# Placement of the ScalarE copies that split the node table into bf16 parts, relative to the weight split, the degree square root and the fast branch

A Trainium2 kernel in raw Bass, reviewed for correctness before it was run.

## The reference

~~~python
import numpy as np
import jax
import jax.numpy as jnp
def _softmax(x, axis=-1):
    return jax.nn.softmax(x, axis=axis)
def _gelu(x):
    return jax.nn.gelu(x, approximate=True)
def _silu(x):
    return jax.nn.silu(x)
def _sigmoid(x):
    return jax.nn.sigmoid(x)
def _layernorm(x, axis=-1, eps=1e-05):
    m = jnp.mean(x, axis=axis, keepdims=True)
    v = jnp.var(x, axis=axis, keepdims=True)
    return (x - m) / jnp.sqrt(v + eps)
def _scatter_add(tgt, idx, src, axis=0):
    return tgt.at[idx].add(src)
def _segment_sum(src, seg, n):
    return jax.ops.segment_sum(src, seg, n)
kernel_name = 'mk_gnn_resnorm_d2_gnn_r32_5f3256'
def setup_inputs(seed: int=0):
    np.random.seed(seed)
    _w = jnp.asarray
    def _rec_inputs():
        import jax
        import jax.numpy as jnp
        _gk = jax.random.key(seed)
        x = -0.0003713 + 1 * jax.random.normal(jax.random.fold_in(_gk, 1), (3125, 128), jnp.float32)
        _s = jax.random.randint(jax.random.fold_in(_gk, 2), (50000,), 0, 3125, jnp.int32)
        _d = jax.random.randint(jax.random.fold_in(_gk, 3), (50000,), 0, 3125, jnp.int32)
        _loop = jnp.arange(3125, dtype=jnp.int32)
        src = jnp.concatenate([_s, _d, _loop])
        dst = jnp.concatenate([_d, _s, _loop])
        _o = jnp.argsort(dst, stable=True)
        src = src[_o]
        dst = dst[_o]
        edge_attr_32 = 0.000312547 + 1.00004 * jax.random.normal(jax.random.fold_in(_gk, 11), (103125, 32), jnp.float32)
        edge_weight = jax.random.uniform(jax.random.fold_in(_gk, 13), (103125,), jnp.float32, 0.0, 1)
        return (x, src, dst, edge_attr_32, edge_weight)
    x, src, dst, edge_attr_32, edge_weight = _rec_inputs()
    def _L0_gnn_setup():
        import jax, jax.numpy as jnp
        import numpy as np
        N = 3125
        E = 15625
        C_IN = 128
        C_OUT = 128
        C_EDGE = 32
        MESSAGE_STEPS = 2
        def _xavier(key, fan_in, fan_out):
            limit = float(np.sqrt(6.0 / (fan_in + fan_out)))
            return jax.random.uniform(key, (fan_in, fan_out), jnp.float32, -limit, limit)
        key = jax.random.key(seed)
        k = jax.random.split(key, 6)
        x = jax.random.normal(k[0], (N, C_IN), jnp.float32)
        edge_index = jax.random.randint(k[1], (2, E), 0, N, jnp.int64)
        edge_attr = jax.random.normal(k[2], (E, C_EDGE), jnp.float32)
        We1 = _xavier(k[3], 2 * C_IN + C_EDGE, C_OUT)
        be1 = jnp.zeros((C_OUT,), jnp.float32)
        We2 = _xavier(k[4], C_OUT, C_OUT)
        be2 = jnp.zeros((C_OUT,), jnp.float32)
        bias = jnp.zeros((C_OUT,), jnp.float32)
        return {'x': x, 'edge_index': edge_index, 'edge_attr': edge_attr, 'We1': We1, 'be1': be1, 'We2': We2, 'be2': be2, 'bias': bias}
    _L0_gnn_all = _L0_gnn_setup()
    _L0_gnn_in = {k: v for k, v in _L0_gnn_all.items() if k in ('We1', 'be1', 'We2', 'be2', 'bias')}
    del _L0_gnn_all
    def _L1_gnn_setup():
        import jax, jax.numpy as jnp
        import numpy as np
        N_NODES = 3125
        N_EDGES = 100000
        D = 128
        def gcn_conv(x, weight, bias, edge_index, edge_weight):
            n = x.shape[0]
            src, dst = (edge_index[0], edge_index[1])
            loop = jnp.arange(n, dtype=src.dtype)
            src = jnp.concatenate([src, loop])
            dst = jnp.concatenate([dst, loop])
            ew = jnp.concatenate([edge_weight, jnp.ones((n,), dtype=edge_weight.dtype)])
            deg = jax.ops.segment_sum(ew, dst, num_segments=n)
            dinv = jnp.where(deg > 0, jax.lax.rsqrt(jnp.where(deg > 0, deg, 1.0)), 0.0)
            norm = dinv[src] * ew * dinv[dst]
            h = x @ weight.T
            msg = h[src] * norm[:, None]
            out = jax.ops.segment_sum(msg, dst, num_segments=n)
            return out + bias
        key = jax.random.key(seed)
        k1, k2, k3, k4, k5 = jax.random.split(key, 5)
        x = jax.random.normal(k1, (N_NODES, D), dtype=jnp.float32)
        weight = jax.random.normal(k2, (D, D), dtype=jnp.float32) * (1.0 / np.sqrt(D))
        bias = jax.random.normal(k3, (D,), dtype=jnp.float32) * 0.01
        edge_weight = jax.random.uniform(k4, (N_EDGES,), dtype=jnp.float32)
        edge_index = jax.random.randint(k5, (2, N_EDGES), 0, N_NODES, dtype=jnp.int64 if jax.config.jax_enable_x64 else jnp.int32)
        return {'x': x, 'weight': weight, 'bias': bias, 'edge_weight': edge_weight, 'edge_index': edge_index}
    _L1_gnn_all = _L1_gnn_setup()
    _L1_gnn_in = {k: v for k, v in _L1_gnn_all.items() if k in ('weight', 'bias')}
    del _L1_gnn_all
    return {'x': x, 'src': src, 'dst': dst, 'edge_attr_32': edge_attr_32, 'edge_weight': edge_weight, 'L0_gnn_We1': _L0_gnn_in['We1'], 'L0_gnn_be1': _L0_gnn_in['be1'], 'L0_gnn_We2': _L0_gnn_in['We2'], 'L0_gnn_be2': _L0_gnn_in['be2'], 'L0_gnn_bias': _L0_gnn_in['bias'], 'L1_gnn_weight': _L1_gnn_in['weight'], 'L1_gnn_bias': _L1_gnn_in['bias']}
def reference(x, src, dst, edge_attr_32, edge_weight, L0_gnn_We1, L0_gnn_be1, L0_gnn_We2, L0_gnn_be2, L0_gnn_bias, L1_gnn_weight, L1_gnn_bias):
    import jax
    import jax.numpy as jnp
    def _L0_gnn_ref(x, edge_index, edge_attr, We1, be1, We2, be2, bias):
        import jax, jax.numpy as jnp
        import numpy as np
        N = 3125
        E = 15625
        C_IN = 128
        C_OUT = 128
        C_EDGE = 32
        MESSAGE_STEPS = 2
        def _xavier(key, fan_in, fan_out):
            limit = float(np.sqrt(6.0 / (fan_in + fan_out)))
            return jax.random.uniform(key, (fan_in, fan_out), jnp.float32, -limit, limit)
        ei = edge_index[0]
        ej = edge_index[1]
        h = x
        for _ in range(MESSAGE_STEPS):
            h_i = h[ei]
            h_j = h[ej]
            edge_input = jnp.concatenate([h_i, h_j, edge_attr], axis=-1)
            m_ij = jax.nn.relu(edge_input @ We1 + be1) @ We2 + be2
            m = jax.ops.segment_sum(m_ij, ej, num_segments=N)
            h = h + m
        return h + bias
    def _L1_gnn_ref(x, weight, bias, edge_weight, edge_index):
        import jax, jax.numpy as jnp
        import numpy as np
        N_NODES = 3125
        N_EDGES = 100000
        D = 128
        def gcn_conv(x, weight, bias, edge_index, edge_weight):
            n = x.shape[0]
            src, dst = (edge_index[0], edge_index[1])
            loop = jnp.arange(n, dtype=src.dtype)
            src = jnp.concatenate([src, loop])
            dst = jnp.concatenate([dst, loop])
            ew = jnp.concatenate([edge_weight, jnp.ones((n,), dtype=edge_weight.dtype)])
            deg = jax.ops.segment_sum(ew, dst, num_segments=n)
            dinv = jnp.where(deg > 0, jax.lax.rsqrt(jnp.where(deg > 0, deg, 1.0)), 0.0)
            norm = dinv[src] * ew * dinv[dst]
            h = x @ weight.T
            msg = h[src] * norm[:, None]
            out = jax.ops.segment_sum(msg, dst, num_segments=n)
            return out + bias
        h = gcn_conv(x, weight, bias, edge_index, edge_weight)
        h = jax.nn.relu(h)
        h = h + x
        return h
    edge_index = jnp.stack([src, dst])
    x = _layernorm(x + _L0_gnn_ref(x, edge_index, edge_attr_32, L0_gnn_We1, L0_gnn_be1, L0_gnn_We2, L0_gnn_be2, L0_gnn_bias), axis=-1)
    x = _layernorm(x + _L1_gnn_ref(x, L1_gnn_weight, L1_gnn_bias, edge_weight, edge_index), axis=-1)
    return x
_drawn_inputs = setup_inputs
def setup_inputs(seed=0):
    import zlib
    import numpy as np
    out = dict(_drawn_inputs(seed))
    spreads = {'L0_gnn_be1': (0.0, 0.1), 'L0_gnn_be2': (0.0, 0.1), 'L0_gnn_bias': (0.0, 2.0)}
    factors = {'edge_weight': 21.334, 'L1_gnn_bias': 8.0}
    for name, (base, spread) in spreads.items():
        noise = np.random.default_rng([zlib.crc32(name.encode()), seed]).standard_normal(out[name].shape)
        drawn = base * np.exp(spread * noise) if base else spread * noise
        out[name] = jnp.asarray(drawn.astype(out[name].dtype))
    for name, factor in factors.items():
        out[name] = (out[name] * factor).astype(out[name].dtype)
    return out
~~~

## The kernel before

This version deadlocked:

~~~text
DeadlockException: Deadlock detected!
simulate(): machine quiescent with 19 timeline(s) still parked — deadlock:
  core 0 I-106: parked on SemWait { wait: SyncWait { sync_type: semaphore, id: 154, ant_name: Some("w_kept"), wait_mode: sem_ge_imm, wait_value: Some(3), wait_reg: None }, receive_overhead_ns: 0 }
  core 0 I-1168: parked on SemWait { wait: SyncWait { sync_type: semaphore, id: 131, ant_name: Some("idx_in0"), wait_mode: sem_ge_imm, wait_value: Some(32), wait_reg: None }, receive_overhead_ns: 8 }
  core 0 I-2700: parked on SemWait { wait: SyncWait { sync_type: semaphore, id: 144, ant_name: Some("oht_made"), wait_mode: sem_ge_imm, wait_value: Some(1), wait_reg: None }, receive_overhead_ns: 12 }
  core 0 I-6096: parked on SemWait { wait: SyncWait { sync_type: semaphore, id: 161, ant_name: Some("part_left"), wait_mode: sem_ge_imm, wait_value: Some(1), wait_reg: None }, receive_overhead_ns: 8 }
  core 0 I-6098: parked on DeviceAcquire { device: Engine { engine: Activation, component: WAIT_STAGE }, role: OTHER, parts: DeviceParts { mask: 65535, mode: 0 } }
  core 0 I-6100: parked on DeviceAcquire { device: Engine { engine: Activation, component: WAIT_STAGE }, role: OTHER, parts: DeviceParts { mask: 65535, mode: 0 } }
  core 0 I-6102: parked on DeviceAcquire { device: Engine { engine: Activation, component: WAIT_STAGE }, role: OTHER, parts: DeviceParts { mask: 65535, mode: 0 } }
[cut]
~~~

Parts that the change does not touch are left out, as marked.

~~~python
import concourse.bass as bass
from concourse import mybir
from contextlib import ExitStack
P = 128
NODES = 3125
EDGES = 103125
CE = 32
TILES = 26
NPAD = TILES * P
CH = 8
HALF = CH // 2
GE = CH * P
NG = -(-EDGES // GE)
PAIRS = (NG - 1) // 2
W = 64
CW = 8
HI = -(-NODES // P)
MID = HI * P // 2
BATCHES = (NG - 5) // 4
OWN_AT = CH - 1
PARTS4 = [(0, 6), (6, 6), (12, 6), (18, 7)]
KEYS = HI * CW
NWIN = -(-NODES // W)
OFF = 8191
BLK = 2 * P
NBLK = NPAD // BLK
EPS = 1e-5
TURN = "EPPEPEP" * 2
SIZE = {"E": 2, "P": 1}
def groups_in(items):
    return sum(SIZE[kind] for kind in items)
TG = groups_in(TURN)
TURNS = NG // TG
E_TURN, P_TURN = TURN.count("E"), TURN.count("P")
E_LAST = E_TURN * TURNS
P_LAST = P_TURN * TURNS
E_LAG, P_LAG = 3, 2
DIRECT = 1
QUADS = [(q, min(4, TILES - q)) for q in range(0, TILES, 4)]
PIECES = [(t, min(7, TILES - t)) for t in range(0, TILES, 7)]
OUT_ACT = [t for t in range(1, 20, 2)]
OUT_DVE = [t for t in range(TILES) if t not in OUT_ACT]
OUTS = [(0, 1), (1, 1), (2, 2)] + QUADS[1:]
FULL = NODES // P
REST = NODES - FULL * P
def build(nc, xT, src_g, src_em, src_row, dst_row, dst_em, w_em, eaT, We1, be1, We2, be2, bias0, W1T, bias1,
          out, p_dram, q_dram, z_dram, base_dram, span_dram, cbase_dram):
    f32, bf16, f16, i32 = mybir.dt.float32, mybir.dt.bfloat16, mybir.dt.float16, mybir.dt.int32
    ALU, ACT, AX = mybir.AluOpType, mybir.ActivationFunctionType, mybir.AxisListType
    ctx = ExitStack()
    with ctx:
        def sb(name, shape, dt=f32):
            return ctx.enter_context(nc.sbuf_tensor(name, shape, dt))
        def sem(name):
            return ctx.enter_context(nc.semaphore(name))
# ... lines 56 to 72 left out
        cw = sb("cw", [4, NPAD])
        node_a = sb("node_a", [P, TILES, P])
        node_b = sb("node_b", [P, TILES, P])
        x1 = sb("x1", [P, TILES, P])
# ... lines 77 to 120 left out
        khot = [khots[:, s, :, :] for s in range(2)]
        adj = sb("adj", [P, HI, 2 * CH * CW])
        part = sb("part", [P, 2 * CH * CW])
        partT = sb("partT", [2 * CH * CW, P])
# ... lines 125 to 137 left out
        flat = [hT, xTs]
        blocks = [adj[:, :, :], node_a[:, 0:HI, :]]
        p_part = [a[:, 0:HI * P // 2] for a in (x1[:, :, :].rearrange("p t f -> p (t f)"),
                                                x1[:, :, :].rearrange("p t f -> p (t f)")[:, HI * P // 2:],
                                                adj[:, :, :].rearrange("p t k -> p (t k)"))]
        p_part = [a.bitcast(bf16).rearrange("p (t f) -> p t f", t=HI) for a in p_part]
        shot = [a.rearrange("p t f -> p (t f)").bitcast(bf16).rearrange("p (t j e) -> p t j e", j=4, e=P)
                for a in (node_a[:, 0:12, :], node_a[:, 12:26, :])]
        numbers = khots[:, :, :, :].rearrange("p s c k -> p (s c k)").bitcast(f16).rearrange("p (t e) -> p t e", t=HI)
        rest = node_b
        sbc = gatq[:, 0:4, :].bitcast(i32)
        low = [flat[s][:, 0:CH * 3 * P // 2].bitcast(bf16).rearrange("p (c j k) -> p c j k", c=CH, j=3)
# ... lines 150 to 162 left out
        ps = ctx.enter_context(nc.psum_tensor("ps", [P, 8, 512], f32))
# ... lines 164 to 174 left out
        grp_in = sem("grp_in")
        x_in = [sem(f"x_in{i}") for i in range(len(PIECES))]
        xs_in = sem("xs_in")
        wpq_in = sem("wpq_in")
# ... lines 179 to 220 left out
        own_copied = sem("own_copied")
        part_cut = sem("part_cut")
        part_left = sem("part_left")
        ehot_made = sem("ehot_made")
        low_made = sem("low_made")
# ... lines 226 to 284 left out
        USES = [PAIRS + 1, PAIRS]
        TAILS = [3 * USES[0] + 2, 3 * USES[1] + 2]
# ... lines 287 to 311 left out
        def turns(eng, step):
            def turn(i):
                for at, kind in enumerate(TURN):
                    step(i, at, i * TG + groups_in(TURN[:at]),
                         i * TURN.count(kind) + TURN[:at].count(kind))
# ... lines 317 to 326 left out
        def place(kind, n):
            return [a for a, k in enumerate(TURN) if k == kind][n]
        def used3(i, at):
            r = TURN[:at].count("P")
            return 2 * (PAIRS + (1 if r % 2 == 0 else 0)) + i * (P_TURN // 2) + r // 2 + 1
        LAST_USE = 2 * (PAIRS + 1) + P_LAST // 2 + 1
        @block.sync
        def _(sp):
            sp.dma_start(dgrp, dst_row.rearrange("(g c p) -> g c p", c=CH, p=P)).then_inc(grp_in, 16)
            sp.dma_start(wpq[:, :, :], We1[0:2 * P, :].rearrange("(a f) n -> f a n", a=2)).then_inc(wpq_in, 16)
            for i in range(0, len(PIECES), 2):
                cols = slice(PIECES[i][0] * P, min(sum(PIECES[i]) * P, NODES))
                sp.dma_start(hT[:, cols], xT[:, cols]).then_inc(x_in[i], 16)
            sp.dma_start(be1_bc[:, :], be1.rearrange("(a n) -> a n", a=1).to_broadcast([P, P])).then_inc(be1_in, 16)
# ... lines 341 to 359 left out
            for p in range(3):
                if p < 2:
                    sp.wait_ge(p_copied, 13 * (p + 1))
                    for s in range(2):
                        sp.dma_start(idx[s][:, :], src_g[s, :, :]).then_inc(idx_in[s], 16)
                    for q, (t0, n) in enumerate(QUADS):
                        sp.wait_ge(q_copied, 13 * p + (t0 + n) // 2)
                        sp.dma_start(q_dram.rearrange("(t p) f -> p t f", p=P)[:, t0:t0 + n, :],
                                     node_b[:, t0:t0 + n, :]).then_inc(q_out, 16)
                else:
                    for q, (t0, n) in enumerate(QUADS):
                        sp.wait_ge(z_even, (t0 + n) // 2)
                        sp.wait_ge(z_odd, (t0 + n) // 2)
# ... lines 373 to 380 left out
                with sp.If(fast == 1):
# ... lines 382 to 385 left out
                    def load(g, s, k, j, q):
# ... lines 387 to 405 left out
                        if type(g) is int and g == 0:
                            sp.wait_ge(q_out, 16 * len(QUADS) * (p + 1))
                        sp.sem_inc(passed, 1)
                        b = sp.value_load(base_row[0:1, bass.ds(g, 1)], min_val=0, max_val=NODES - 1)
# ... lines 410 to 429 left out
                with sp.Else():
                    sp.wait_ge(q_out, 16 * len(QUADS) * (min(p, 1) + 1))
                    sp.wait_ge(idx_in[0], 16 * (min(p, 1) + 1))
                    with sp.Fori(0, NG) as g:
                        sp.wait_ge(g_group, nth(p, g) + 1)
# ... lines 435 to 442 left out
            for t0, n in OUTS:
                sp.wait_ge(out_dve, sum(t < t0 + n for t in OUT_DVE))
                sp.wait_ge(out_act, sum(t < t0 + n for t in OUT_ACT))
                full = min(n, FULL - t0)
                sp.dma_start(out[t0 * P:(t0 + full) * P, :].rearrange("(t p) f -> p t f", p=P) if full > 0 else
                             out[FULL * P:NODES, :],
                             node_b[:, t0:t0 + full, :] if full > 0 else node_b[0:REST, FULL, :]).then_inc(out_out, 16)
            sp.wait_ge(out_out, 16 * len(OUTS))
            sp.wait_ge(p_out, 32 * len(QUADS))
            sp.wait_ge(q_out, 32 * len(QUADS))
            sp.wait_ge(z_out, 16 * len(QUADS))
        @block.gpsimd
        def _(pool):
# ... lines 456 to 463 left out
            pool.iota(iota_lo[:, :], pattern=[[1, P]], base=0, channel_multiplier=0,
                      allow_small_or_imprecise_dtypes=True).then_inc(pool_const, 1)
            pool.iota(numbers, pattern=[[P, HI], [0, P]], base=-MID, channel_multiplier=1,
                      allow_small_or_imprecise_dtypes=True).then_inc(pool_const, 1)
            pool.memset(cw[:, :], 0.0).then_inc(pool_const, 1)
# ... lines 469 to 477 left out
            for p in range(3):
                table = p_dram if p < 2 else z_dram
                if p < 2:
                    pool.wait_ge(p_out, 16 * len(QUADS) * (p + 1))
                else:
                    pool.wait_ge(z_out, 16 * len(QUADS))
                with pool.If(fast == 1):
                    def gather(g, s, k, j, q):
                        pool.wait_ge(idx_in[s], 16 * used(p, s, k))
                        for h in range(2):
                            if again(p, g):
                                pool.wait_ge(pre_added, 2 * (nth(p, g) - 2) + h + 1)
                            pool.sem_inc(passed, 1)
                            for c in range(h * HALF, min((h + 1) * HALF, gathered(g))):
                                rows(gat[s][:, c, :], table, idx[s][:, c:c + 1]).then_inc(rows_in[s][h], 16)
                    def gather3(slot, use, scattered):
# ... lines 494 to 524 left out
        def _(pe):
# ... lines 526 to 542 left out
            for p in range(3):
# ... lines 544 to 573 left out
                with pe.If(fast == 1):
                    def own_part(j, q):
                        done = batch(p, q) * 4 + j
                        pe.wait_ge(shot_made, done + 1)
                        if j == 0:
                            if not (p == 0 and type(q) is int and q == 0):
                                pe.wait_ge(own_copied, batch(p, q))
                            if type(q) is int and q == 0:
                                pe.wait_ge(part_left, 2 * len(QUADS) * (p + 1))
                                pe.wait_ge(part_cut, 2 * len(QUADS) * (p + 1))
                        t0, n = PARTS4[j]
                        for t in range(t0, t0 + n):
                            for k in range(3):
                                mm = nc.tensor.matmul(ps_own, p_part[k][:, t, :],
                                                      shot[j % 2][:, t - t0, :, :].rearrange("p j e -> p (j e)"),
                                                      start=(t == 0 and k == 0), stop=(t == HI - 1 and k == 2))
                        mm.then_inc(own_mm, 1)
                    def products(g, s, k, j, q):
# ... lines 592 to 635 left out
                    def block_sums(q, slot, first):
                        pe.wait_ge(adj_copied, (q + 1) * CH)
                        if not first:
                            pe.wait_ge(part_copied, q)
                        for t in range(HI):
                            mm = nc.tensor.matmul(ps[:, 6, 0:2 * CH * CW], node_b[:, t, :], blocks[slot][:, t, :],
                                                  start=(t == 0), stop=(t == HI - 1))
                        mm.then_inc(part_mm, 1)
                    def turn_sums(q, added):
# ... lines 645 to 664 left out
                        if TURN[at] == "P":
                            scatter3(n, r % 2, i, at, None if start and r < 2 else adds(i, at))
                            return
                        adjacency(n, 0, start and r == 0)
                        if not (start and r < 2):
                            turn_sums(n - 2, None if start and r == 2 else adds(i, at))
                        if not (start and r < 1):
                            block_sums(n - 1, (r + 1) % 2, start and r == 1)
                        if not (start and r < 2):
                            merge_sums(n - 2, (r + 1) % 3)
                        adjacency(n, 1, False)
                    if p < 2:
                        products(0, 0, 1, 1, 0)
                        own_part(0, 0)
                        groups(pe, step)
                    else:
                        turns(pe, step3)
                        done = TG * TURNS - 2 * E_LAG - P_LAG
                        turn_sums(E_LAST - 2, done + 2)
                        block_sums(E_LAST - 1, 1, False)
                        merge_sums(E_LAST - 2, (E_LAST - 2) % 3)
                        turn_sums(E_LAST - 1, done + 6)
                        merge_sums(E_LAST - 1, (E_LAST - 1) % 3)
                        scatter3(P_LAST, 0, None, None, done + 3)
                with pe.Else():
                    with pe.Fori(0, NG) as g:
                        n = nth(p, g)
                        if p < 2:
                            pe.wait_ge(g_lhs, n + 1)
                            pe.wait_ge(g_ea, 16 * (n + 1))
                            pe.wait_ge(g_qw, 16 * (n + 1))
                            for h in range(2):
                                last = pre_products(0, h)
                            last.then_inc(g_pre, 1)
                            pe.wait_ge(g_relu, n + 1)
                        else:
                            pe.wait_ge(g_rows, 16 * CH * (n + 1))
                        pe.sem_inc(passed, 1)
                        with pe.Fori(0, NWIN) as w:
                            pe.wait_ge(g_hot, n * NWIN + w + 1)
                            scatter_products(p, 0).then_inc(g_scat, 1)
                def counted(b):
                    if b >= 4:
                        pe.wait_ge(cb_added, b - 3)
                    nc.tensor.matmul(ps[:, b % 4, 0:BLK], be2_row[:, :], cw[:, b * BLK:(b + 1) * BLK],
                                     start=True, stop=True).then_inc(cb_mm, 1)
                def updated(b):
                    nc.tensor.matmul(ps[:, 4 + b % 4, 0:BLK], we2[:, :], aggT[:, b * BLK:(b + 1) * BLK],
                                     start=True, stop=True).then_inc(m_mm, 1)
                if p == 0:
                    pe.wait_ge(agg_clear, 1)
                    for b in range(NBLK):
                        counted(b)
                        if b >= 4:
                            pe.wait_ge(m_added, b - 3)
                        updated(b)
                if p == 1:
                    pe.wait_ge(agg_clear, 3)
                    pe.wait_ge(dchain, 1)
                    for b in range(NBLK + 2):
                        if b < NBLK:
                            if b >= 4:
                                pe.wait_ge(m_added, NBLK + b - 3)
                            updated(b)
                        if b >= 2:
                            q = (b - 2) // 2
                            pe.wait_ge(m_added, NBLK + b - 1)
                            if q >= 4 and b % 2 == 0:
                                pe.wait_ge(u_copied, q - 3)
                            pe.sem_inc(passed, 1)
                            for t in (2 * b - 4, 2 * b - 3):
                                tr = nc.tensor.transpose(ps[:, q % 4, t % 4 * P:(t % 4 + 1) * P],
                                                         hT[:, t * P:(t + 1) * P], ident[:, :])
                            if b % 2 or b == NBLK + 1:
                                tr.then_inc(u_tr, 1)
                    pe.wait_ge(u_copied, len(QUADS))
                    for q, (t0, n) in enumerate(QUADS):
                        pe.wait_ge(z_even, (t0 + n) // 2)
                        pe.wait_ge(z_odd, (t0 + n) // 2)
                        if q >= 4:
                            pe.wait_ge(z_copied, q - 3)
                        for t in range(t0, t0 + n):
                            tr = nc.tensor.transpose(ps[:, q % 4, (t - t0) * P:(t - t0 + 1) * P],
                                                     node_b[:, t, :], ident[:, :])
                        tr.then_inc(z_tr, 1)
                    pe.wait_ge(z_copied, len(QUADS))
            pe.wait_ge(agg_clear, 4)
            for q, (t0, n) in enumerate(QUADS):
                if q >= 4:
                    pe.wait_ge(y_scaled, QUADS[q - 4][0] + QUADS[q - 4][1])
                for t in range(t0, t0 + n):
                    mm = nc.tensor.matmul(ps[:, q % 4, (t - t0) * P:(t - t0 + 1) * P],
                                          aggT[:, t * P:(t + 1) * P], w1t[:, :], start=True, stop=True)
                mm.then_inc(y_mm, 1)
        @block.scalar
        def _(act):
            for i in range(1, len(PIECES), 2):
                cols = slice(PIECES[i][0] * P, min(sum(PIECES[i]) * P, NODES))
                act.dma_start(hT[:, cols], xT[:, cols]).then_inc(x_in[i], 16)
            def split_weight(k):
                nc.scalar.copy(w_part[k], ws[:, :] if k == 0 else w_left).then_inc(w_split, 1)
                act.wait_ge(w_split, 2 * k + 1)
                nc.scalar.copy(wp[:, k, :], w_part[k]).then_inc(w_kept, 1)
            for p in range(3):
                if p < 2:
                    if p:
                        act.wait_ge(p_out, 16 * len(QUADS))
                    for j in range(TILES // 2):
                        act.wait_ge(p_mm, 13 * p + j + 1)
                        nc.scalar.copy(node_a[:, 2 * j:2 * j + 2, :],
                                       ps[:, j % 4, 0:2 * P].rearrange("p (t f) -> p t f", t=2)
                                       ).then_inc(p_copied, 1)
                        if j % 2 or j == TILES // 2 - 1:
                            t0, n = QUADS[j // 2]
                            act.wait_ge(p_copied, 13 * p + j + 1)
                            act.dma_start(p_dram.rearrange("(t p) f -> p t f", p=P)[:, t0:t0 + n, :],
                                          node_a[:, t0:t0 + n, :]).then_inc(p_out, 16)
                    if p == 0:
                        act.wait_ge(flag_ready, 1)
                        fast = act.value_load(flag[0:1, 0:1], min_val=0, max_val=1)
                    for q, (t0, n) in enumerate(QUADS):
                        n = min(n, HI - t0)
                        nc.scalar.copy(p_part[0][:, t0:t0 + n, :], node_a[:, t0:t0 + n, :]).then_inc(part_cut, 1)
                    for q, (t0, n) in enumerate(QUADS):
                        n = min(n, HI - t0)
                        act.wait_ge(part_left, 2 * len(QUADS) * p + q + 1)
                        nc.scalar.copy(p_part[1][:, t0:t0 + n, :], rest[:, t0:t0 + n, :]).then_inc(part_cut, 1)
                    if p == 0:
                        act.wait_ge(meta_in, 48)
                        for k in range(3):
                            if k:
                                act.wait_ge(w_split, 2 * k)
                            split_weight(k)
                    else:
                        act.wait_ge(dchain, 3)
                        nc.scalar.activation(dtmp[:, :], dtmp[:, :], ACT.Sqrt).then_inc(ln_std, 1)
                    with act.If(fast == 1):
                        def relu(g, s, k, j, q):
                            if j == 3 and q is not None:
                                act.wait_ge(own_mm, batch(p, q) * 4 + 4)
                                nc.scalar.copy(own_rows[:, :, :], ps_own.rearrange("p (j e) -> p j e", e=P)
                                               ).then_inc(own_copied, 1)
                            n = nth(p, g)
                            added = gathered(g)
                            act.wait_ge(pre_added, 2 * n + 1)
                            m = msg[s][:, 0:HALF, :]
                            nc.scalar.activation(m, m, ACT.Relu).then_inc(relu_done, 1)
                            if added < CH:
                                act.wait_ge(pre_mm, 2 * n + 2)
                                nc.scalar.activation(msg[s][:, added, :], ps_pre(s, 1)[:, (added % HALF) * P:], ACT.Relu)
                            act.wait_ge(pre_added, 2 * n + 2)
                            m = msg[s][:, HALF:added, :]
                            nc.scalar.activation(m, m, ACT.Relu).then_inc(relu_done, 1)
                        groups(act, relu)
                    with act.Else():
                        with act.Fori(0, NG) as g:
                            act.wait_ge(g_add, 2 * nth(p, g) + 2)
                            nc.scalar.activation(msg[0][:, :, :], msg[0][:, :, :], ACT.Relu).then_inc(g_relu, 1)
                if p == 1:
                    act.wait_ge(p_out, 2 * 16 * len(QUADS))
                    for q, (t0, n) in enumerate(QUADS):
                        act.wait_ge(u_tr, q + 1)
                        nc.scalar.copy(node_a[:, t0:t0 + n, :],
                                       ps[:, q % 4, 0:n * P].rearrange("p (t f) -> p t f", f=P)).then_inc(u_copied, 1)
                    act.wait_ge(ln_var, TILES)
                    nc.scalar.activation(std[:, :], mv[:, :, 1], ACT.Sqrt, bias=eps[:, 0:1]).then_inc(ln_std, 1)
                    act.wait_ge(q_out, 2 * 16 * len(QUADS))
                    act.wait_ge(ln_scale, 2)
                    for t in range(1, TILES, 2):
                        nc.scalar.activation(node_b[:, t, :], node_a[:, t, :], ACT.Identity, bias=zshift[:, t:t + 1],
                                             scale=zscale[:, t:t + 1]).then_inc(z_odd, 1)
                    for q, (t0, n) in enumerate(QUADS):
                        act.wait_ge(z_tr, q + 1)
                        nc.scalar.copy(aggT[:, t0 * P:(t0 + n) * P], ps[:, q % 4, 0:n * P]).then_inc(z_copied, 1)
            def twice_x():
                act.wait_ge(ln_scale, 4)
                for t in range(1, TILES, 2):
                    nc.scalar.activation(x1[:, t, :], node_a[:, t, :], ACT.Identity, bias=xshift[:, t:t + 1],
                                         scale=xscale[:, t:t + 1]).then_inc(x_odd, 1)
            with act.If(fast == 1):
                def copy_block(q, m, slot, first):
                    if not first:
                        act.wait_ge(part_mm, q - 1)
                    for b in range(CH // 2):
                        act.wait_ge(adj_mm, (q * 2 + m) * (CH // 2) + b + 1)
                        k = (m * CH + 2 * b) * CW
                        nc.scalar.copy(blocks[slot][:, :, k:k + 2 * CW].rearrange("p t (c j) -> p c t j", c=2),
                                       ps[:, b, 0:2 * KEYS].rearrange("p (c t j) -> p c t j", c=2, t=HI)
                                       ).then_inc(adj_copied, 1)
                def weigh_low(g, q, m, first):
                    if not first:
                        act.wait_ge(adj_mm, ((q - 1) * 2 + m + 1) * (CH // 2))
                    for c in range(DIRECT, CH):
                        if c in (DIRECT, HALF):
                            act.wait_ge(ehot_made, (q * 2 + m) * 2 + c // HALF + 1)
                        at = bass.ds((g + m) * CH + c, 1)
                        for w in (1, 2):
                            last = nc.scalar.mul(low[m][:, c, w, :], lowhot[m][:, c, :], wp[:, w, at])
                    last.then_inc(low_made, 1)
                def copy_sums(q, first):
                    act.wait_ge(part_mm, q + 1)
                    if not first:
                        act.wait_ge(partT_mm, q)
                    nc.scalar.copy(part[:, :], ps[:, 6, 0:2 * CH * CW]).then_inc(part_copied, 1)
                def copy_turned(q, first):
                    act.wait_ge(partT_mm, q + 1)
                    if not first:
                        act.wait_ge(merge_mm, q)
                    nc.scalar.copy(partT[:, :], ps[:, 7, 0:P]).then_inc(partT_copied, 1)
                def step3(i, at, g, n):
                    r = TURN[:at].count(TURN[at])
                    start = type(i) is int
                    if TURN[at] == "P":
                        return
                    weigh_low(g, n, 0, start and r < 1)
                    if not (start and r < 2):
                        copy_sums(n - 2, start and r == 2)
                    if not (start and r < 1):
                        copy_block(n - 1, 1, (r + 1) % 2, start and r < 3)
                    if start and r == 1:
                        act.wait_ge(x_even, TILES // 2)
                        act.wait_ge(x_odd, TILES // 2)
                    weigh_low(g, n, 1, start and r < 1)
                    copy_block(n, 0, r % 2, start and r < 2)
                    if not (start and r < 2):
                        copy_turned(n - 2, start and r == 2)
                    if start and r == 0:
                        twice_x()
                turns(act, step3)
                copy_sums(E_LAST - 2, False)
                copy_block(E_LAST - 1, 1, 1, False)
                copy_turned(E_LAST - 2, False)
                copy_sums(E_LAST - 1, False)
                copy_turned(E_LAST - 1, False)
            with act.Else():
                twice_x()
                act.wait_ge(x_even, TILES // 2)
                act.wait_ge(x_odd, TILES // 2)
            for q, (t0, n) in enumerate(QUADS):
                act.wait_ge(y_mm, q + 1)
                for t in range(t0, t0 + n):
                    nc.scalar.mul(node_a[:, t, :], ps[:, q % 4, (t - t0) * P:(t - t0 + 1) * P], dinv[:, t:t + 1]
                                  ).then_inc(y_scaled, 1)
            act.wait_ge(ln_var, 2 * TILES)
            nc.scalar.activation(std[:, :], mv[:, :, 1], ACT.Sqrt, bias=eps[:, 0:1]).then_inc(ln_std, 1)
            act.wait_ge(ln_scale, 5)
            for t in OUT_ACT:
                nc.scalar.activation(node_b[:, t, :], node_a[:, t, :], ACT.Identity, bias=xshift[:, t:t + 1],
                                     scale=rstd[:, t:t + 1]).then_inc(out_act, 1)
        @block.vector
        def _(dve):
            V = nc.vector
            V.memset(hT[:, NODES:NPAD], 0.0).then_inc(dve_const, 1)
            V.memset(be2_row[:, :], 0.0).then_inc(dve_const, 1)
            V.memset(parts[:, :], 1.0).then_inc(dve_const, 1)
            dve.wait_ge(dve_const, 3)
            V.memset(parts[0:1, :], 0.0).then_inc(dve_const, 1)
            V.memset(ones[:, :], 1.0).then_inc(dve_const, 1)
            V.memset(eps[:, :], EPS).then_inc(dve_const, 1)
            for s in range(2):
                V.memset(tally[s][:, :, :], 1.0).then_inc(dve_const, 1)
            for s in range(3):
                V.memset(mrg[s][:, :], 0.0).then_inc(mrg_clear, 1)
            dve.wait_ge(grp_in, 16)
            V.tensor_reduce(cmin[:, :], dgrp, AX.X, ALU.min).then_inc(bounds, 1)
            V.scalar_tensor_tensor(dreal, dgrp, float(NODES), dgrp, ALU.is_lt, ALU.mult
                                   ).then_inc(bounds, 1)
            dve.wait_ge(bounds, 2)
            V.tensor_reduce(cmax[:, :], dreal, AX.X, ALU.max).then_inc(bounds, 1)
            V.tensor_reduce(bmin[:, :], cmin[:, :], AX.X, ALU.min).then_inc(bounds, 1)
            V.tensor_copy(cint[:, :], cmin[:, :]).then_inc(bounds, 1)
            dve.wait_ge(bounds, 5)
            V.tensor_reduce(bmax[:, :], cmax[:, :], AX.X, ALU.max).then_inc(bounds, 1)
            V.tensor_tensor(cspan[:, :], cmax[:, :], cmin[:, :], ALU.subtract).then_inc(bounds, 1)
# ... lines 939 to 1006 left out
            def twice_x():
                dve.wait_ge(ln_scale, 4)
                for t in range(0, TILES, 2):
                    V.tensor_scalar(x1[:, t, :], node_a[:, t, :], mv[:, t, 0:1], xscale[:, t:t + 1],
                                    ALU.subtract, ALU.mult).then_inc(x_even, 1)
            dve.wait_ge(be1_in, 16)
            for p in range(3):
                if p < 2:
                    if p == 0:
                        flags()
                    if p:
                        dve.wait_ge(q_out, 16 * len(QUADS))
                    for j in range(TILES // 2):
                        dve.wait_ge(q_mm, 13 * p + j + 1)
# ... lines 1021 to 1053 left out
                with dve.If(fast == 1):
# ... lines 1055 to 1079 left out
                    def table_parts():
                        base = 2 * len(QUADS) * p
                        dve.wait_ge(q_out, 16 * len(QUADS) * (p + 1))
                        for q, (t0, n) in enumerate(QUADS):
                            n = min(n, HI - t0)
                            dve.wait_ge(part_cut, base + q + 1)
                            V.tensor_tensor(rest[:, t0:t0 + n, :], node_a[:, t0:t0 + n, :], p_part[0][:, t0:t0 + n, :],
                                            ALU.subtract).then_inc(part_left, 1)
                        for q, (t0, n) in enumerate(QUADS):
                            n = min(n, HI - t0)
                            dve.wait_ge(part_cut, base + len(QUADS) + q + 1)
                            V.tensor_tensor(p_part[2][:, t0:t0 + n, :], rest[:, t0:t0 + n, :],
                                            p_part[1][:, t0:t0 + n, :], ALU.subtract).then_inc(part_left, 1)
                        dve.wait_ge(part_left, base + 2 * len(QUADS))
                        dve.wait_ge(p_out, 16 * len(QUADS) * (p + 1))
                        own_hots(0, 0)
                    def own_hots(j, q):
# ... lines 1097 to 1110 left out
                    def vector_step(g, s, k, j, q):
# ... lines 1112 to 1119 left out
                        for h in range(2):
                            dve.wait_ge(rows_in[s][h], rows_of(p, s, h, g, k))
                            dve.wait_ge(pre_mm, 2 * n + h + 1)
                            c0, c1 = h * HALF, min((h + 1) * HALF, gathered(g))
                            V.tensor_tensor(msg[s][:, c0:c1, :],
                                            ps_pre(s, h)[:, 0:(c1 - c0) * P].rearrange("p (c f) -> p c f", f=P),
# ... lines 1126 to 1134 left out
                    def add_sums(kind, g, n, bank, before):
                        if before is None:
                            dve.wait_ge(z_copied, len(QUADS))
                        for m in range(SIZE[kind]):
                            dve.sem_inc(passed, 1)
# ... lines 1140 to 1213 left out
                with dve.Else():
                    if p == 2:
                        dve.wait_ge(z_copied, len(QUADS))
                        twice_x()
                    if p == 1:
# ... lines 1219 to 1222 left out
                    with dve.Fori(0, NG) as g:
                        n = nth(p, g)
                        dve.wait_ge(g_group, n + 1)
                        if p < 2:
                            V.tensor_single_scalar(idxd[:, :], dsts[:, bass.ds(g * CH, CH)], float(NPAD - 1),
                                                   ALU.min).then_inc(g_idxd, 1)
                            V.memset(iota_win[:, :], 0.0).then_inc(g_lhs, 1)
                            dve.wait_ge(g_rows, 16 * CH * (n + 1))
# ... lines 1231 to 1267 left out
                if p == 1:
                    dve.wait_ge(x_joined, 1)
                    def tile_stats(t):
                        dve.wait_ge(u_copied, t // 4 + 1)
                        V.bn_stats(stats[:, t, :], node_a[:, t, :]).then_inc(ln_stats, 1)
                    for b in range(NBLK):
                        cols = slice(b * BLK, (b + 1) * BLK)
# ... lines 1275 to 1292 left out
                    V.scalar_tensor_tensor(zshift[:, :], mv[:, :, 0], -1.0, zscale[:, :], ALU.mult, ALU.mult
                                           ).then_inc(ln_scale, 1)
                    dve.wait_ge(q_out, 2 * 16 * len(QUADS))
                    for t in range(0, TILES, 2):
                        V.tensor_scalar(node_b[:, t, :], node_a[:, t, :], mv[:, t, 0:1], zscale[:, t:t + 1],
                                        ALU.subtract, ALU.mult).then_inc(z_even, 1)
                        if t == 0:
# ... lines 1300 to 1304 left out
            dve.wait_ge(x_odd, TILES // 2)
            for q, (t0, n) in enumerate(QUADS):
                y = node_a[:, t0:t0 + n, :]
                dve.wait_ge(y_scaled, t0 + n)
                V.tensor_tensor(y, y, bias1_bc[:, :].unsqueeze(1).to_broadcast([P, n, P]), ALU.add).then_inc(y_made, 1)
# ... lines 1310 to 1312 left out
                for t in range(t0, t0 + n):
                    V.bn_stats(stats[:, t, :], node_a[:, t, :]).then_inc(ln_stats, 1)
            dve.wait_ge(z_out, 16 * len(QUADS))
            for t in range(TILES):
                dve.wait_ge(ln_stats, TILES + t + 1)
# ... lines 1318 to 1323 left out
            for t in OUT_DVE:
                V.tensor_scalar(node_b[:, t, :], node_a[:, t, :], mv[:, t, 0:1], rstd[:, t:t + 1],
                                ALU.subtract, ALU.mult).then_inc(out_dve, 1)
def kernel(**inputs):
# ... lines 1328 to 1349 left out
    args = {n: nc.dram_tensor(n, a.shape, mybir.dt.from_np(a.dtype), kind="ExternalInput").ap()
            for n, a in arrays.items()}
    out = nc.dram_tensor("out", (NODES, P), f32, kind="ExternalOutput").ap()
    scratch = {n: nc.dram_tensor(n, (NPAD, P), f32, kind="Internal").ap() for n in ("p_dram", "q_dram", "z_dram")}
    build(nc, out=out, base_dram=nc.dram_tensor("base_dram", (NG,), i32, kind="Internal").ap(),
          cbase_dram=nc.dram_tensor("cbase_dram", (NG * CH,), i32, kind="Internal").ap(),
          span_dram=nc.dram_tensor("span_dram", (2 * NG,), f32, kind="Internal").ap(), **scratch, **args)
# ... lines 1357 to 1359 left out
~~~

## The change

The fast path of the two message-passing steps replaces one gathered chunk per group with a one-hot matmul over the node table. The table is cut into three bf16 parts that together carry fp32 precision. ScalarE makes the first two parts and VectorE forms the residues. The change moves ScalarE's share to the start of its fast branch, after the edge-weight split and the degree square root, so that the engines that need those earlier results are no longer held behind the table split.

~~~diff
--- before.py
+++ after.py
@@ -781,15 +781,8 @@
                                           node_a[:, t0:t0 + n, :]).then_inc(p_out, 16)
                     if p == 0:
                         act.wait_ge(flag_ready, 1)
                         fast = act.value_load(flag[0:1, 0:1], min_val=0, max_val=1)
-                    for q, (t0, n) in enumerate(QUADS):
-                        n = min(n, HI - t0)
-                        nc.scalar.copy(p_part[0][:, t0:t0 + n, :], node_a[:, t0:t0 + n, :]).then_inc(part_cut, 1)
-                    for q, (t0, n) in enumerate(QUADS):
-                        n = min(n, HI - t0)
-                        act.wait_ge(part_left, 2 * len(QUADS) * p + q + 1)
-                        nc.scalar.copy(p_part[1][:, t0:t0 + n, :], rest[:, t0:t0 + n, :]).then_inc(part_cut, 1)
                     if p == 0:
                         act.wait_ge(meta_in, 48)
                         for k in range(3):
                             if k:
@@ -814,8 +807,15 @@
                                 nc.scalar.activation(msg[s][:, added, :], ps_pre(s, 1)[:, (added % HALF) * P:], ACT.Relu)
                             act.wait_ge(pre_added, 2 * n + 2)
                             m = msg[s][:, HALF:added, :]
                             nc.scalar.activation(m, m, ACT.Relu).then_inc(relu_done, 1)
+                        for q, (t0, n) in enumerate(QUADS):
+                            n = min(n, HI - t0)
+                            nc.scalar.copy(p_part[0][:, t0:t0 + n, :], node_a[:, t0:t0 + n, :]).then_inc(part_cut, 1)
+                        for q, (t0, n) in enumerate(QUADS):
+                            n = min(n, HI - t0)
+                            act.wait_ge(part_left, 2 * len(QUADS) * p + q + 1)
+                            nc.scalar.copy(p_part[1][:, t0:t0 + n, :], rest[:, t0:t0 + n, :]).then_inc(part_cut, 1)
                         groups(act, relu)
                     with act.Else():
                         with act.Fori(0, NG) as g:
                             act.wait_ge(g_add, 2 * nth(p, g) + 2)
~~~

## The check

The check is the build for the chip, then a run in the instruction-level simulator with its race detector on. The run must end, and the outputs must be finite and agree with the reference within bounds. The ways it can end:

A. it passes
B. a data race: two accesses to the same memory (SBUF, PSUM or DRAM) that nothing orders, a PSUM bank conflict among them
C. a semaphore race: a wait that different increments can meet, or an increment or clear that is not ordered with a wait and can change what the wait sees
D. deadlock or hang: instructions wait on each other for ever, whether the build finds the cycle, the simulator stops, or the run times out
E. NaN or inf turns up in an output or on the way
F. wrong values: finite, but they differ from the reference by more than the check allows
G. a read of memory that was never written or still holds another tile's data, or an access out of bounds
H. the build refuses the kernel: no space, an operand or instruction that the hardware rules do not allow, or a check of the builder such as low-precision accumulation
I. the chip stops the program with an error

## The review, before the run

**The old cycle.** ScalarE stood at `act.wait_ge(part_left, ...)` for value 1, ahead of `split_weight`. Something was parked on `w_kept` >= 3, which only `split_weight` feeds. VectorE had not reached its first `part_left` subtract. Now `split_weight` runs first, and nothing visible in it needs `part_left`. The copies also leave the slow path, where no `part_left` increment is visible. That cycle is open.

**Counts.** `len(QUADS)` is 7. Each pass adds 14 to `part_cut` (7+7) and 14 to `part_left`. VectorE waits `base + q + 1`, then `base + 7 + q + 1`, with base 14p. ScalarE waits 14p+q+1. PE waits 14(p+1) on both. All are reachable and in order.

**Pass 1.** ScalarE now waits `dchain` >= 3 before any `part_cut`. This is safe only if VectorE completes that chain before `table_parts`. The code is not shown. A chain placed after `table_parts` would be a new deadlock.

**Buffers.**
- `node_a` into `p_part[0]`: ScalarE has already waited `p_copied` 13p+13. Safe.
- `rest` is `node_b`: VectorE waits `q_out` 112(p+1) before overwriting the DMA source. Safe.
- `p_part[2]` reads `rest` after `part_cut`, which follows `part_left`, so the same-engine dependency is covered.
- `shot` overlays `node_a`. `own_hots(0, 0)` follows the full `part_left` and `p_out` 112(p+1). Safe.
- Pass 1 rewrites `x1` and `node_a` only after pass-1 `p_mm`, which PE issues after its last pass-0 reads. Safe.
- Slices: `HI` is 25 and the last quad shrinks to one tile. `PARTS4` has 6 or 7 tiles, matching 12 and 14 fp32 tiles viewed as bf16. Safe.

**Own chunk.** `BATCHES` is 24, so 96 of the 101 groups per pass appear to use it. ScalarE copies `ps_own` after `own_mm` 4·batch+4. PE restarts that bank after `own_copied` reaches the batch number. The numbers close.

**Least trusted place: `relu` against `vector_step`.** For a group with `added == 7`, ScalarE waits `pre_mm` 2n+2 and reads `ps_pre(s, 1)[:, (added % HALF) * P:]`, columns 384 to 511. VectorE waits `rows_in[s][1]` and the same `pre_mm` 2n+2. It then reads `ps_pre(s, h)[:, 0:(c1 - c0) * P]`, columns 0 to 383, on the same 128 partitions.

If `ps_pre(s, 1)` is one 512-column bank, as this indexing implies, two engines read one bank. ScalarE's `pre_added` 2n+2 wait, which would order them, comes after its read. The earlier `pre_added` 2n+1 covers only half 0. No visible VectorE wait names the ScalarE read.

The Trainium skill's page "PSUM — Partial Sum Buffer" says that ScalarE and VectorE colliding on one bank and quadrant is an error even for two reads at disjoint columns. In time, ScalarE's half-0 relu covers 512 elements per partition and VectorE's half-1 add 384. Gather arrival moves the VectorE read, so overlap over about 192 such groups is plausible. Elsewhere in the visible code each bank has one reading engine per phase. Moving the `pre_added` 2n+2 wait above this activation would order the two reads. The old run stopped before reaching this code.

**PSUM reuse.** The own-chunk read has no increment of its own. The later `relu_done` covers it, provided PE scatters group g before `products(g+2)`. That order is hidden.

**Numerics.** Three bf16 parts recover about 24 bits and the one-hot is exact. `numbers` spans -1600 to 1599, exact in fp16. The own groups avoid the padded last group.

**Build.** The moved instructions already built once, so a refusal is unlikely.

The main doubt about the forecast is whether the detector counts two reads of a bank as a conflict.

Chances: A 0.36, B 0.37, C 0.03, D 0.12, E 0.02, F 0.05, G 0.03, H 0.01, I 0.01.

Forecast: B.

## The result

The version failed with a data race.

~~~text
PsumBankConflict: PSUM bank conflict (core 0): Activation READ(ps) and the earlier DVE READ(ps) both use PSUM bank 3, partitions 0-31, and nothing orders them: the earlier instruction is DVE instruction #106 and engine Activation is only synchronized with DVE instructions through #105. Two engines may not access one 2048-byte PSUM bank within the same 32-partition quadrant at the same time, reads included and whether or not their bytes overlap (here partitions 0-127 on DVE and 0-127 on Activation): the bank is one single-ported RAM per partition and the hardware does not arbitrate. On trn2 the NEFF runs to completion and NRT reports TRAINIUM_NC_ERROR_TYPE_PSUM_COLLISION (NRT_EXEC_COMPLETED_WITH_ERR, code 1004), a colliding read can return corrupted data and a colliding Activation or DVE write is mostly dropped; measured for every pairing of a PE write, an Activation read or write and a DVE read or write in one block, clean across quadrants and across banks. Order the two with a semaphore wait, or put them on different banks. (neuron-cc's scheduler fences such pairs, in a pass concourse does not run; Tile serializes the accesses to each PSUM bank.)
Prior Instruction I-8881 : DVE TensorTensor wait:S[pre_mm]>=R[DVE_tmp_8878] out=[dt.float32@msg1_set+512:[[1024, 128], [1, 384]]] in=[dt.float32@ps_set+1536:[[4096, 128], [1, 384]], dt.float32@gat1_set+512:[[1024, 128], [1, 384]]] op=AluOpType.add  update:S[pre_added]++1
Current Instruction I-6155 : ACT Activation wait:S[pre_mm]>=R[Activation_tmp_6152] out=[dt.float32@msg1_set+896:[[1024, 128], [1, 128]]] in=[dt.float32@ps_set+1920:[[4096, 128], [1, 128]], 0, 1, 0] func=ActivationFunctionType.Relu 
~~~

## The repair

A later version passed the same check. Against the failing version:

~~~diff
--- before.py
+++ after.py
@@ -796,22 +796,21 @@
                             if j == 3 and q is not None:
                                 act.wait_ge(own_mm, batch(p, q) * 4 + 4)
                                 nc.scalar.copy(own_rows[:, :, :], ps_own.rearrange("p (j e) -> p j e", e=P)
                                                ).then_inc(own_copied, 1)
                             n = nth(p, g)
                             added = gathered(g)
                             act.wait_ge(pre_added, 2 * n + 1)
                             m = msg[s][:, 0:HALF, :]
                             nc.scalar.activation(m, m, ACT.Relu).then_inc(relu_done, 1)
+                            act.wait_ge(pre_added, 2 * n + 2)
                             if added < CH:
-                                act.wait_ge(pre_mm, 2 * n + 2)
                                 nc.scalar.activation(msg[s][:, added, :], ps_pre(s, 1)[:, (added % HALF) * P:], ACT.Relu)
-                            act.wait_ge(pre_added, 2 * n + 2)
                             m = msg[s][:, HALF:added, :]
                             nc.scalar.activation(m, m, ACT.Relu).then_inc(relu_done, 1)
                         for q, (t0, n) in enumerate(QUADS):
                             n = min(n, HI - t0)
                             nc.scalar.copy(p_part[0][:, t0:t0 + n, :], node_a[:, t0:t0 + n, :]).then_inc(part_cut, 1)
                         for q, (t0, n) in enumerate(QUADS):
                             n = min(n, HI - t0)
                             act.wait_ge(part_left, 2 * len(QUADS) * p + q + 1)
                             nc.scalar.copy(p_part[1][:, t0:t0 + n, :], rest[:, t0:t0 + n, :]).then_inc(part_cut, 1)
~~~

## Why

**The fault.** For a group in which `gathered(g)` is less than `CH`, ScalarE and VectorE both read the half-1 bank of `ps_pre(s, 1)`, and neither waits for the other. The failing ScalarE code in `relu` was, in order:

- `act.wait_ge(pre_added, 2 * n + 1)` and the half-0 Relu
- `act.wait_ge(pre_mm, 2 * n + 2)`
- the Relu on `ps_pre(s, 1)[:, (added % HALF) * P:]`
- only then `act.wait_ge(pre_added, 2 * n + 2)`

On VectorE, half `h` waits `dve.wait_ge(pre_mm, 2 * n + h + 1)` and then adds `ps_pre(s, h)[:, 0:(c1 - c0) * P]` into `msg[s]`. For h = 1 that is the same value, 2n+2. Once PE has raised `pre_mm` that far, no wait shown holds either reader for the other's read of that bank: VectorE also waits for its gathered rows, and ScalarE for the half-0 add.

**The arithmetic of the message.**

- VectorE reads `ps_set+1536` with width 384. 1536 / 512 = 3, so this is bank 3, columns 0 to 383, three chunks.
- It writes `msg1_set+512`, chunk 4 onward. So `s` is 1, `h` is 1, and `added` is 4 + 3 = 7.
- ScalarE reads `ps_set+1920`. 1920 − 1536 = 384 = (7 % 4) · 128, so this is columns 384 to 511 of the same bank.
- It writes `msg1_set+896`, which is 7 · 128, chunk 7.

Both read all 128 partitions. The columns do not overlap, but the bank and the quadrants are the same, and that is the unit the tool checks.

ScalarE "is only synchronized with DVE instructions through #105", while the half-1 add is #106. This fits a ScalarE wait on `pre_added` 2n+1, which covers the half-0 add and nothing later. The `pre_mm` wait orders ScalarE after PE, not after VectorE. Both waits take register-held values, so the message does not name the loop trip.

**What the change did.** The change does not touch these `relu` lines. The version before ended in a deadlock, and moving the table-part copies into the fast branch let the run go far enough to meet this pair. The moved copies did not cause the race. They stand unchanged in the version that passed.

**The repair.** One line removes the fault: `act.wait_ge(pre_added, 2 * n + 2)` now stands above the `if added < CH:` read. VectorE's half-1 add raises `pre_added` (the message shows `update:S[pre_added]++1`), so ScalarE's read starts only after VectorE's read of the bank has completed. This is a real ordering and not a way to quiet the check.

The deleted `act.wait_ge(pre_mm, 2 * n + 2)` is a simplification. The half-1 add itself waits for that `pre_mm` value, so the new wait already implies it. Keeping the old line beside the new one would be redundant and should also pass (not run). The final Relu on `msg[s][:, HALF:added, :]` keeps its protection, since the wait still precedes it.

**Not settled.** The message does not show whether the two reads overlapped in simulated time, only that nothing ordered them. The cost of the later ScalarE read was not shown. Which increments protect the bank from PE's next write lies partly in lines left out, though the repaired version passed.

## On a chip

Yes, if the two reads meet in time: the Trainium skill's page "PSUM — Partial Sum Buffer" says that a ScalarE read and a VectorE read of one bank and quadrant raise `PSUM_COLLISION`, disjoint columns included, and that colliding reads mostly return wrong data while the run ends with status 1004. The tool message agrees on the collision and on code 1004, and says that a colliding read can return corrupted data. No run shown tells whether the reads would overlap in this kernel on silicon.

## The review in hindsight

The review named the fault, the two lines and the bank. The step that decided it was comparing the waits of two readers of one bank: both stop at `pre_mm` 2n+2, and "ScalarE's `pre_added` 2n+2 wait, which would order them, comes after its read." It also worked out columns 384 to 511 against 0 to 383 for `added == 7`, which the message confirms as `ps_set+1920` and `ps_set+1536`. The cure it proposed, moving that wait above the activation, is the repair that passed. It also looked beyond the moved lines, into code that the earlier run had stopped short of.

One part of the argument carried less than it seemed to. The review supported the forecast with timing: "so overlap over about 192 such groups is plausible." The tool's complaint rests on the missing order, "nothing orders them", so no estimate of instruction lengths was needed.

The remaining doubt, "whether the detector counts two reads of a bank as a conflict", left A at 0.36, almost level with B. For the chip, the page the review cited had already answered yes. For the checker, the message now does. The suspicion about `dchain` in pass 1 was fairly marked as hidden code, and the passing version closes it.

## What to carry to other kernels

When two engines read one PSUM bank, look for a wait by one on an increment that the other makes on completion of its read. A wait that both have on the matmul orders each of them after PE, but not against each other. Disjoint columns and read-only access give no protection within one bank and quadrant. When a change clears a deadlock, review the unchanged code behind it too, because the earlier run stopped without completing it.
